# A change to a kernel

A Trainium2 kernel in raw Bass. Each change is traced through the code before it is run; then its result is given, and at the end why.

## The inputs

From the reference program:

~~~python
kernel_name = 'mk_macaron_d2_jaxref_r8_0ed636'
~~~

The reference program's inputs, by name, type and shape:

~~~text
L0_attn_x: float32 [1, 2048, 128]
L0_attn_A_log: float32 [128, 16]
L0_attn_W_B: float32 [16, 128]
L0_attn_W_C: float32 [128, 16]
L0_attn_D_skip: float32 [128]
L0_attn_log_dt: float32 [128]
L0_attn_W_in: float32 [256, 128]
L0_attn_b_in: float32 [256]
L0_attn_W_out: float32 [128, 128]
L0_attn_b_out: float32 [128]
L0_attn_ln_g: float32 [128]
L0_attn_ln_b: float32 [128]
L0_ffn_router_w: float32 [128, 8]
L0_ffn_router_b: float32 [8]
L0_ffn_expert_w: float32 [8, 128, 128]
L0_ffn_expert_b: float32 [8, 128]
L1_attn_Wq: float32 [128, 128]
L1_attn_Wk: float32 [128, 128]
L1_attn_Wv: float32 [128, 128]
L1_attn_Wo: float32 [128, 128]
L1_ffn_w1_w: float32 [512, 128]
L1_ffn_w1_s: float32 [512]
L1_ffn_w2_w: float32 [512, 128]
L1_ffn_w2_s: float32 [512]
L1_ffn_h1_w: float32 [512, 512]
L1_ffn_h1_s: float32 [512]
L1_ffn_h2_w: float32 [512, 512]
L1_ffn_h2_s: float32 [512]
L1_ffn_w3_w: float32 [128, 512]
L1_ffn_w3_s: float32 [128]
~~~

## The kernel

This version passes the check below. Parts that the changes do not touch are left out, as marked.

~~~python
import math
from contextlib import ExitStack
import numpy as np
import concourse.bass as bass
from concourse import mybir
F32 = mybir.dt.float32
F32R = mybir.dt.float32r
BF16 = mybir.dt.bfloat16
I32 = mybir.dt.int32
ALU = mybir.AluOpType
ACT = mybir.ActivationFunctionType
AX = mybir.AxisListType
P = 128
T = 2048
D = 128
NT = T // P
CH = 512
NC = T // CH
TPC = CH // P
E = 8
S = 16
HID = 512
HB = HID // P
NH = 16
DK = D // NH
G = 4
NG = NH // G
STEPS = NC * NG
EPS = 1e-5
NEG = -1e30
SCALE = 1.0 / math.sqrt(DK)
LAG = 6
PARTS = 3
PAIRS = [(a, b) for a in range(PARTS) for b in range(PARTS)]
KR = len(PAIRS) * DK
LEAD = 0.45
MR = 2
QS, PR = 4, 8
COL = {}
for _name, _n in (("ln_g", 1), ("ln_b", 1), ("b_x", 1), ("b_z", 1), ("D_skip", 1), ("log_dt", 1),
                  ("w1_s", HB), ("w2_s", HB), ("h1_s", HB), ("h2_s", HB), ("w3_s", 1), ("A_log", S)):
    COL[_name] = (sum(n for _, n in COL.values()), _n)
NCOL = sum(n for _, n in COL.values())
ROW = {}
for _name, _n in (("router_b", E), ("expert_b", E * D), ("b_out", D), ("log_dt", D), ("A_log", S * D)):
    ROW[_name] = (sum(n for _, n in ROW.values()), _n)
NROW = sum(n for _, n in ROW.values())
BIAS_N = ROW["log_dt"][0]
BIAS_ROWS = (0, 64, 96)
EBIAS = len(BIAS_ROWS)
EB_LO, EB_N = ROW["expert_b"][0], E * D + D
ANY = tuple(range(8))
SCORE, VALUE, MAXES, SIDE = (0, 1, 2), 3, (4, 5, 6), (6, 7)
FGS = 4
LOADS = PARTS
Q = 4
J2 = 2 * NT
FW = {"w1": (0, HID), "w2": (HID, HID), "h1": (2 * HID, HB * HID), "h2": (2 * HID + HB * HID, HB * HID),
      "w3": (2 * HID + 2 * HB * HID, HB * D)}
NFW = 2 * HID + 2 * HB * HID + HB * D
NFC = NFW // CH
# ... lines 62 to 74 stand in the diff
        self.fg_slot, self.fg_before, self.fg_user, self.n_fg = {}, {}, {}, 0
        self.rt_before, self.rt_user = {}, None
        self.glu_place, self.n_glu = {}, 0
        self.mlp_before, self.mlp_user = {}, {}
        self.queue_before, self.queue_last, self.tile_number, self.tiles = {}, {}, {}, []
    def add(self, stage, *args, banks=()):
        key = (stage, *args)
        self.asked.append(key)
        self.pools[key] = banks
        if stage == "expert":
            slot = (args[1] % 2, args[2] % 2)
            self.half_before[args] = self.half_slot.get(slot)
            self.half_slot[slot] = args
        if stage in ("glu", "hid", "down"):
            self.fg_slot[key] = self.n_fg % FGS
            self.fg_before[key] = self.fg_user.get(self.n_fg % FGS)
            self.fg_user[self.n_fg % FGS] = key
            self.n_fg += 1
        if stage == "glu":
            self.glu_place[key] = self.n_glu
            self.glu_place[self.n_glu] = key
            self.n_glu += 1
        if stage == "enter":
            self.mlp_before[args] = self.mlp_user.get(args[1] % 2)
            self.mlp_user[args[1] % 2] = args
        if stage == "proj2" and args[2] == 0:
            self.rt_before[args[:2]], self.rt_user = self.rt_user, args[:2]
        if stage in ("max", "score", "value", "proj2", "loadq"):
            self.queue_before[key] = self.queue_last.get(stage)
            self.queue_last[stage] = key
# ... lines 105 to 110 stand in the diff
        self.kinds[kind] = self.kinds.get(kind, 0) + 1
        self.nth[engine][key] = self.kinds[kind]
    def settle(self):
        jobs, waiting, follow = [], {}, {}
        for key in self.asked:
            for engine, ns, after, *more in stage_jobs(self, *key):
                jobs.append((engine, key, ns, after, more[0] if more else 0, more[1] if len(more) > 1 else ()))
        number = {(engine, key): i for i, (engine, key, *_) in enumerate(jobs)}
        opens = [0.0] * len(jobs)
        for i, (engine, key, _, after, *_) in enumerate(jobs):
            waiting[i] = 0
            for one in after:
                if one in number:
                    waiting[i] += 1
                    follow.setdefault(one, []).append(i)
                else:
                    opens[i] = max(opens[i], self.ended[one])
        can = {engine: [] for engine in ENGINES}
        events = [(opens[i], i) for i in range(len(jobs)) if not waiting[i]]
        events.sort()
        left, now = len(jobs), min(self.idle_at.values())
        while left:
            while events and events[0][0] <= now:
                i = events.pop(0)[1]
                can[jobs[i][0]].append(i)
            moved = False
            for engine in ENGINES:
                if self.idle_at[engine] > now:
                    continue
                for i in sorted(can[engine]):
                    _, key, ns, _, lag, gives = jobs[i]
                    banks = []
                    for pool in self.pools[key] if engine == PE else ():
                        free = [b for b in pool if b not in banks and self.free_at[b] <= now]
                        if free:
# ... lines 146 to 151 stand in the diff
                        self.free_at[b] = math.inf
                    can[engine].remove(i)
                    self.put(engine, key)
                    left -= 1
                    self.idle_at[engine] = now + ns
                    end = now + ns + lag + HOP
                    self.ended[engine, key] = end
                    for ref in gives:
                        self.free_at[self.bank[ref][0]] = end
                    for j in follow.get((engine, key), ()):
                        waiting[j] -= 1
                        opens[j] = max(opens[j], end - HOP if jobs[j][0] == engine and not lag else end)
                        if waiting[j] == 0:
                            events.append((opens[j], j))
                            events.sort()
                    moved = True
                    break
            if not moved:
                times = [t for t in [*self.idle_at.values(), *self.free_at] if now < t < math.inf] + [t for t, _ in events[:1]]
                assert times, [(e, [jobs[i][1] for i in sorted(can[e])][:4]) for e in ENGINES] + [jobs[k][:2] for k, n in waiting.items() if n][:20]
                now = min(times)
        self.asked = []
    def run(self, segment):
        for stage, args, banks in segment:
            self.add(stage, *args, banks=banks)
    def wave(self, entries):
        turn = 0
        while any(turn < start + len(segments) for start, segments in entries):
            for start, segments in entries:
                if 0 <= turn - start < len(segments):
                    self.run(segments[turn - start])
# ... lines 183 to 191 stand in the diff
        which, c = a
        if stage == "stats":
            before = {"moe1": [("in", f"x{c}")], "outer": [(GPS, ("sum", 0, c, t)) for t in range(TPC)],
                      "moe2": [(DVE, ("ssmout", c))], "mlp1": [(GPS, ("sum", 1, c, t)) for t in range(TPC)],
                      "att": [(DVE, ("out", 0, c))], "mlp2": [(DVE, ("wo", c))]}[which]
            return [(DVE, 950, before)]
        if stage == "aggr":
            outer = which == "outer"
            return [(DVE, 900 if outer else 700, [(DVE, ("stats", which, c))]), (GPS, 1200 if outer else 1100, [(DVE, key)])]
        if stage == "apply":
            return [(DVE, 1250, [(GPS, ("aggr", "outer" if which == "inner" else which, c))])]
        layer = ("mlp1", "mlp2").index(which) if which[:3] == "mlp" else None
        free = ()
        if layer is not None:
            user = plan.mlp_before.get((layer, c), plan.mlp_user.get(c % 2))
            free = [(PE, ("down", *user))] if user else []
        return [(PE, 550, [(DVE, ("apply", which, c)), ("in", "first"), *free])]
    if stage in ("logits", "bias", "top", "shift", "rank", "best", "pick", "gate"):
        n = a
        return {"logits": lambda: [(SCA, 630, [(PE, ("turn", ("moe1", "moe2")[a[0]], a[1]))], 0, [("turn", ("moe1", "moe2")[a[0]], a[1], 0)]),
                                   (PE, 1400, [(SCA, key)])],
                "bias": lambda: [(DVE, 320, [(PE, ("logits", *n))], 0, [("logits", *n, 0)])],
                "top": lambda: [(DVE, 200, [(DVE, ("bias", *n))])],
                "shift": lambda: [(DVE, 200, [(DVE, ("top", *n))]), (SCA, 300, [(DVE, key)])],
                "rank": lambda: [(DVE, 200, [(DVE, ("shift", *n))])],
                "best": lambda: [(DVE, 450, [(DVE, ("rank", *n)), (SCA, ("shift", *n))])],
                "pick": lambda: [(DVE, 350, [(DVE, ("best", *n))])],
                "gate": lambda: [(DVE, 250, [(DVE, ("pick", *n))])]}[stage]()
    if stage == "expert":
        layer, c, t = a
        before = plan.half_before[a]
        return [(PE, 2180, [(SCA, ("logits", layer, c)), ("in", "experts")] + [(SCA, ("ebias", r)) for r in range(EBIAS)]),
                (SCA, 1500, [(PE, key), (DVE, ("gate", layer, c))] + ([(GPS, ("sum", *before))] if before else [])),
                (DVE, 690, [(SCA, key)])]
    if stage == "mix":
        return [(DVE, 690, [(DVE, ("expert", *a))], 0, [("expert", *a, 0), ("expert", *a, 1)]), (GPS, 980, [(SCA, ("expert", *a))])]
    if stage == "sum":
        return [(GPS, 1000, [(DVE, ("mix", *a)), (GPS, ("mix", *a))])]
    if stage == "residual":
        return [(GPS, 3300, [(DVE, ("apply", "inner", *a))])]
    if stage in ("affine", "proj", "zgate", "bscale", "mixc", "skip", "gated", "ssmout"):
        c, = a
        return {"affine": lambda: [(SCA, 630, [(PE, ("turn", "inner", c))], 0, [("turn", "inner", c, 0)])],
                "proj": lambda: [(PE, 1750, [(SCA, ("affine", c)), ("in", "ssm")]), (SCA, 630, [(PE, key)], 0, [("proj", c, 0)])],
                "zgate": lambda: [(DVE, 700, [(PE, ("proj", c))], 0, [("proj", c, 1)]), (SCA, 630, [(DVE, key)]), (PE, 1300, [(SCA, ("proj", c))])],
                "bscale": lambda: [(DVE, 1100, [(PE, ("zgate", c)), (SCA, ("zgate", c)), (SCA, ("rate_clip",))], 0, [("zgate", c, 0)])],
                                "mixc": lambda: [(PE, 900, [(SPQ, ("regroup",))])],
                "skip": lambda: [(DVE, 760, [(PE, ("mixc", c))], 0, [("mixc", c, 0)])],
                "gated": lambda: [(DVE, 760, [(DVE, ("skip", c)), (DVE, ("bscale", c))]), (PE, 1600, [(DVE, key)] + [(SCA, ("ebias", r)) for r in range(EBIAS)])],
                "ssmout": lambda: [(DVE, 700, [(PE, ("gated", c)), (GPS, ("residual", c))], 0, [("gated", c, 0)])]}[stage]()
    powers = [(SCA, ("powers", n)) for n in range(S // 2)]
    if stage == "ebias":
        r, = a
        return [(SCA, 1200, [(DVE, ("ebias", r - 1))] if r else [("in", "rows")])] + ([(DVE, 1400, [(SCA, key)])] if r + 1 < EBIAS else [])
    if stage == "powers":
        return [(SCA, 500, [(DVE, ("rate_clip",))])]
    if stage == "krow":
        return [(PE, 950, powers), (SCA, 500, [(PE, key)], 0, [key + (0,)])]
    if stage == "reload":
        return [(SPQ, 450, [(GPS, ("lowpart", *a))], 2500)]
    if stage == "lowpart":
        n, = a
        return [(SPQ, 450, [("in", "mlp")] + ([(SPQ, ("reload", n - 2))] if n >= 2 else []), 3000), (SCA, 630, [(SPQ, key)]),
                (GPS, 1300, [(SCA, key)] + ([(DVE, ("lowpart", n - 2))] if n >= 2 else [])), (DVE, 700, [(GPS, key)])]
    simple = {"decay_exp": lambda: [(SCA, 2200, [("in", "params")]), (DVE, 200, [(SCA, key)])],
# ... lines 257 to 259 left out
              "rate_clip": lambda: [(DVE, 150, [(DVE, ("rate",))]), (PE, 400, [(DVE, ("step_clip",))]), (SCA, 200, [(PE, key)], 0, [key + (0,)])],
              "decays": lambda: [(SCA, 2000, [(DVE, ("rate",))])],
              "skew": lambda: [(SPQ, 3000, [(SCA, ("krow", q)) for q in range(S * P // CH)], 3000), (GPS, 800, powers)],
# ... lines 263 to 265 left out
              "scan": lambda: [(DVE, 750, [(SCA, ("state",)), (GPS, ("skew",))])],
# ... lines 267 to 269 left out
              "lowmax": lambda: [(DVE, 150, [(DVE, ("lowpart", n)) for n in range(NFC)]), (GPS, 2500, [(DVE, key)])],
              "lowflag": lambda: [(DVE, 150, [(GPS, ("lowmax",))])],
# ... lines 272 to 275 left out
def lows(layer, c, k):
    if k == 0:
        return [(GPS, ("keep", layer, c, o)) for o in range(HB - 1)] + [(DVE, ("keepv", layer, c))]
    return [(DVE, ("hid", layer, c, k, o)) for o in range(HB)]
def fg_given(before):
# ... lines 281 to 286 left out
    return [(GPS, ("keep", *before[1:]))] if before[3] < HB - 1 else [(DVE, ("keepv", *before[1:3]))]
def late_jobs(plan, key, *a):
    stage = key[0]
    behind = [(PE, plan.queue_before[key])] if plan.queue_before.get(key) else []
    if stage == "enter":
        turned = ("turn", ("mlp1", "mlp2")[a[0]], a[1])
        return [(SCA, 640, [("phase", 0), (PE, turned)]), (DVE, 720, [(SCA, key)], 0, [turned + (0,)])]
# ... lines 294 to 305 left out
    if stage in ("keep", "keepv"):
        layer, c, ob = (*a, HB - 1)[:3]
        made = (SCA, 640, [(DVE, ("glu", layer, c, ob))] + ([("phase", 2)] if layer else []))
        return [made, (GPS, 1300, [(SCA, key)]) if stage == "keep" else (DVE, 720, [(SCA, key)])]
# ... lines 310 to 312 left out
    if stage == "xcopy":
        return [(SCA, 640, [(PE, ("turn", "att", *a))], 0, [("turn", "att", *a, 0)])]
    if stage == "rope":
        return [(SPQ, 900, [("phase", 0)] + ([(DVE, ("proj2", a[0], 1, 1))] if a[0] >= 0 else []), 4000)]
    if stage == "ones":
        return [(SPQ, 400, [("phase", 0 if a[0] < NC // 2 else 1)], 2000)]
    if stage == "proj2":
        c, what, k = a
        before = plan.rt_before[c, what]
        return [(PE, 880, [(SCA, ("xcopy", c)), *behind]),
                (DVE, 720, [(PE, key), (SPQ, ("rope", c - 2))] + ([(GPS, ("rsplit", *before))] if before else []), 0, [key + (0,)])]
    if stage == "rsum":
        c, what = a
        return [(GPS, 1300, [(DVE, ("proj2", *a, 0)), (DVE, ("proj2", *a, 1))]),
                (SCA, 640, [(GPS, key)] + ([(SPQ, ("rsplit", c - 1, what))] if c else []))]
    if stage == "rest":
        return [(GPS, 1300, [(SCA, ("rsum", *a))])]
    if stage == "rsplit":
        return [(SCA, 640, [(GPS, ("rest", *a))]), (GPS, 1300, [(SCA, key)]), (SPQ, 400, [(GPS, key)], 3000)]
    if stage == "loadk":
        c, = a
        return [(SPQ, LOADS * 450, [(SPQ, ("rsplit", c, 1)), ("phase", 0 if c < NC // 2 else 1)], 10000)]
    if stage == "loadq":
        s, = a
        free = [(PE, ("value", s - QS, TPC * ((s - QS) // NG + 1) - 1))] if s >= QS else []
        return [(SPQ, LOADS * 450, [(SPQ, ("rsplit", s // NG, 0)), ("phase", 0 if s % QS < QS // 2 else 1)] + free, 3500)]
# ... lines 339 to 348 left out
    if stage == "rows":
        s, = a
        return [(PE, 450, [(DVE, ("tops", s))]), (DVE, 450, [(PE, key)] + ([(GPS, ("rows", s - 2))] if s >= 2 else []), 0, [key + (0,)]),
                (GPS, 1100, [(DVE, key)], 1800)]
    if stage == "score":
# ... lines 354 to 356 left out
        free = [(PE, ("value", *plan.tiles[tile - PR // G]))] if tile >= PR // G else [("phase", 1)]
        return [(PE, 4 + 0.42 * n + (59 if k >= TPC * c else 0), [(GPS, ("rows", s)), *behind] + [(SPQ, ("ones", q)) for q in range(c + 1)]),
                (SCA, 0.845 * n + 169, [(PE, key)] + free, 0, [key + (0,)])]
# ... lines 360 to 363 left out
        after = [(DVE, ("evict", s - 1))] if s and not k else []
        return [(PE, 55 + 1.86 * n, [(SCA, ("score", s, k, hh)) for hh in range(G)] + [(SCA, ("val", k // TPC)), *behind, *after])]
    if stage == "evict":
        s, = a
        return [(DVE, 690, [("phase", 1), (PE, ("value", s, TPC * (s // NG + 1) - 1))] + ([(PE, ("finish", s - 1))] if s else []))]
    if stage == "finish":
        s, = a
        c, g = divmod(s, NG)
        free = [(PE, ("ctx", c - 1))] if g == 0 and c else []
        return [(PE, 600, [(DVE, ("evict", s)), *free]), (DVE, 700, [(PE, key)], 0, [key + (0,)])]
    if stage == "ctx":
        c, = a
        free = [(PE, ("wo", c - 1))] if c else []
        return [(PE, 600, [(DVE, ("finish", NG * c + g)) for g in range(NG)] + free), (SCA, 640, [(PE, key)], 0, [key + (0,)])]
# ... lines 378 to 381 left out
def moe_steps(layer, c):
# ... lines 383 to 385 left out
    steps += [[("turn", (which, c), (ANY,))], one("logits", (ANY,)), [], one("bias"), one("top"), one("shift"),
              one("rank"), one("best"), one("pick")]
    for t in range(TPC):
        part = lambda stage, banks=(): [(stage, (layer, c, t), banks)]
        steps += [(one("gate") if t == 0 else []) + part("expert", (ANY, ANY)), part("mix"), part("sum")]
    return steps
def front_steps(c):
    one = lambda stage, banks=(): [(stage, (c,), banks)]
    steps = norm_steps("outer", c)[:2] + [[], [("apply", ("inner", c), ())], one("residual")]
    return steps + [[("turn", ("inner", c), (ANY,))], one("affine"), one("proj", (ANY, ANY)), one("zgate", (ANY,)), one("bscale")]
# ... lines 396 to 398 left out
def param_steps():
    one = lambda stage, args=(), banks=(): [(stage, args, banks)]
    steps = [one("decay_exp"), one("step_exp"), one("step_clip"), one("rate")]
    steps += [one("rate_clip", (), (ANY,)) + one("powers", (0,))] + [one("powers", (n,)) for n in range(1, S // 2)]
    steps += [one("decays")] + [one("krow", (q,), (ANY,)) for q in range(S * P // CH)]
# ... lines 404 to 412 left out
def mlp_steps(layer, c, pool, pool_in=ANY):
    part = lambda stage, *n, banks=(): [(stage, (layer, c, *n), banks)]
    which = ("mlp1", "mlp2")[layer]
    steps = norm_steps(which, c) + [[("turn", (which, c), (pool_in,))] + part("enter")]
    for ob in range(HB):
# ... lines 418 to 420 left out
        steps.append(seg + (part("keepv") if ob == HB - 1 else []))
# ... lines 422 to 425 left out
def prepare_steps(c, pool):
# ... lines 427 to 429 left out
    steps += [[("turn", ("att", c), (pool,))] + one("xcopy")]
# ... lines 431 to 446 left out
def make_plan():
# ... lines 448 to 452 left out
    plan.wave([(LAG * c, tail_steps(c) + moe_steps(1, c) + ([next(mlp[c]) for _ in range(MLP_IN - 1)] if c < 2 else [])) for c in range(NC)])
# ... lines 454 to 485 left out
    def go(steps, c, n, beside, per_step):
        for _ in range(n):
# ... lines 488 to 490 left out
            if c >= NC - 2:
                for _ in range(per_step):
                    next(beside, None)
    def mlps(steps, beside, per_step):
        for first in range(0, NC, 2):
# ... lines 496 to 498 left out
            ahead = [c for _ in range(MLP_IN) for c in (first + 2, first + 3)] if first + 2 < NC else []
            for c in cs:
                for _ in range(HB):
# ... lines 502 to 509 left out
        for _ in beside:
# ... lines 511 to 523 left out
    for s in range(STEPS):
# ... lines 525 to 528 left out
        if s == STEPS - 2:
            jobs = (next(mlp[q]) for _ in range(MLP_IN) for q in (0, 1))
# ... lines 531 to 557 left out
def build(nc, dram, out):
    plan = make_plan()
    nt, nv, na, ng, ns = (plan.nth[engine] for engine in (PE, DVE, SCA, GPS, SPQ))
    place = plan.bank
# ... lines 562 to 567 left out
    with ExitStack() as ctx:
        filled = [ctx.enter_context(nc.semaphore(f"filled{b}")) for b in range(8)]
        read = [ctx.enter_context(nc.semaphore(f"read{b}")) for b in range(8)]
        signals = ("x_in0 x_in1 x_in2 x_in3 ld_first ld_experts ld_rows ld_params ld_cols ld_idx ld_ssm ld_att ld_raw0 ld_raw1 fw_in0 fw_in1 k_out k_in y_rows regrouped "
                   "k_ones0 k_ones1 k_ones2 k_ones3 rope0 rope1 krows0 krows1 krows2 krows3 kparts0 kparts1 kparts2 kparts3 "
                   "qparts0 qparts1 qparts2 qparts3 qrows0 qrows1 qrows2 qrows3 mrows0 mrows1 mrows2 mrows3 y_out "
                   "constants cleared phase stat aggr var rstd xn topped shifted exped ranked best denom hot rdenom gates first_c last_c "
# ... lines 575 to 585 left out
        psum = ctx.enter_context(nc.psum_tensor("psum", [P, 8, CH], F32))
# ... lines 587 to 594 left out
        ident = sb("ident", [P, P])
# ... lines 596 to 640 left out
        krow = sb("krow", [1, S, 2 * P])
# ... lines 642 to 701 left out
        for key in plan.engines[SCA]:
# ... lines 703 to 708 left out
        def _(e):
            e.dma_start(X[:, tile_rows(0), :], xin[:, tile_rows(0), :]).then_inc(sem["x_in0"], 16)
            e.dma_start(ident[:], dram["ident"]).then_inc(sem["ld_first"], 16)
# ... lines 712 to 730 left out
            def skew():
                b, f = place["krow", S * P // CH - 1, 0]
                e.wait_ge(read[b], f + 1)
                e.dma_start(scratch.rearrange("s t -> (s t)").unsqueeze(0), krow[:].rearrange("p s t -> p (s t)")).then_inc(sem["k_out"], 16)
# ... lines 735 to 750 left out
            def rope_load(c):
                c += 2
                e.wait_ge(sem["phase"], 4)
# ... lines 754 to 758 left out
            def ones(c):
                e.wait_ge(sem["phase"], 4 if c < NC // 2 else 8)
# ... lines 761 to 766 left out
            def loadk(c):
                e.wait_ge(sem["phase"], 4 if c < NC // 2 else 8)
# ... lines 769 to 772 left out
            def loadq(s):
                c, g = divmod(s, NG)
                e.wait_ge(sem[f"qparts{c}"], 16 * PARTS)
                e.wait_ge(sem["phase"], 4 if s % QS < QS // 2 else 8)
# ... lines 777 to 786 left out
            does = {"skew": skew, "lowpart": raw_in, "regroup": regroup, "reload": reload, "rope": rope_load, "ones": ones, "rsplit": rsplit, "loadk": loadk, "loadq": loadq, "out": out_store}
            for stage, *args in plan.engines[SPQ]:
                does[stage](*args)
            e.wait_ge(sem["y_out"], 16 * NC)
        @block.gpsimd
        def _(e):
# ... lines 793 to 796 left out
            e.memset(krow[:], 0.0).then_inc(sem["constants"], 1)
# ... lines 798 to 802 left out
            def mix(layer, c, t):
                both = rest[:, c % 2, t % 2, 0, :]
                e.wait_ge(sem["last_c"], na["expert", layer, c, t])
# ... lines 806 to 808 left out
            def total(layer, c, t):
                other, (b0, f0), (b1, f1) = half[:, c % 2, t % 2, :], place["expert", layer, c, t, 0], place["expert", layer, c, t, 1]
# ... lines 811 to 841 left out
            def phase(n):
                e.drain().then_inc(sem["phase"], 1)
                if n == 0:
                    e.wait_ge(sem["phase"], 4)
# ... lines 846 to 868 left out
            does = {"aggr": aggr, "mix": mix, "sum": total, "residual": residual, "skew": skewed_carry, "lowpart": lowpart,
                    "lowmax": lowmax_all, "phase": phase, "keep": keep, "rsum": rsum, "rest": rest_of, "rsplit": rsplit, "rows": rows_out}
            for stage, *args in plan.engines[GPS]:
                does[stage](*args)
        @block.scalar
        def _(e):
# ... lines 875 to 888 left out
            def logits(layer, c):
                b, f = place["turn", ("moe1", "moe2")[layer], c, 0]
# ... lines 891 to 895 left out
            def expert(layer, c, t):
                (b0, f0), (b1, f1) = place["expert", layer, c, t, 0], place["expert", layer, c, t, 1]
# ... lines 898 to 907 left out
            def affine(c):
                b, f = place["turn", "inner", c, 0]
# ... lines 910 to 912 left out
            def proj(c):
                b, f = place["proj", c, 0]
                e.wait_ge(filled[b], f + 1)
                e.activation(XP[:, tokens(c)], psum[:, b, :], ACT.Identity, bias=col("b_x")).then_inc(read[b], 1)
            def zgate(c):
                b, f = place["proj", c, 1]
# ... lines 919 to 928 left out
            def rate_clip():
                b, f = place["rate_clip", 0]
# ... lines 931 to 940 left out
            def krow_out(q):
                b, f = place["krow", q, 0]
                e.wait_ge(sem["constants"], 1)
                e.wait_ge(filled[b], f + 1)
                e.activation(krow[:, 4 * q:4 * q + 4, P - 1:2 * P - 1], psum[0:1, b, :].rearrange("p (s t) -> p s t", s=4), ACT.Copy).then_inc(read[b], 1)
# ... lines 946 to 966 left out
            def phase(n):
                e.drain().then_inc(sem["phase"], 1)
            def enter(layer, c):
                b, f = place["turn", ("mlp1", "mlp2")[layer], c, 0]
                e.wait_ge(sem["phase"], 4)
# ... lines 972 to 980 left out
            def keep(layer, c, ob):
                (b, f), gk = place["glu", layer, c, ob, 1], fg_slot["glu", layer, c, ob]
                if layer == 1:
                    e.wait_ge(sem["phase"], 12)
# ... lines 985 to 1015 left out
            def xcopy(c):
                b, f = place["turn", "att", c, 0]
# ... lines 1018 to 1034 left out
            def score(s, k, hh):
# ... lines 1036 to 1039 left out
                else:
                    e.wait_ge(sem["phase"], 8)
# ... lines 1042 to 1050 left out
            does = {"ebias": split, "logits": logits, "shift": shift, "expert": expert, "affine": affine, "proj": proj, "zgate": zgate,
                    "decay_exp": decay_exp, "step_exp": step_exp, "rate_clip": rate_clip, "powers": two_powers, "decays": decays,
                    "krow": krow_out, "conv_in": conv_in, "reverse": reverse, "state": state, "conv_out": conv_out, "lowpart": rounding, "phase": phase,
                    "enter": enter, "glu": glu, "keep": keep, "keepv": keepv, "hid": hid, "down": down, "xcopy": xcopy, "rsum": rsum,
                    "rsplit": rsplit, "val": val, "score": score, "ctx": ctx_out}
            for stage, *args in plan.engines[SCA]:
                does[stage](*args)
        @block.vector
        def _(e):
# ... lines 1060 to 1105 left out
            def bias(layer, c):
                b, f = place["logits", layer, c, 0]
# ... lines 1108 to 1111 left out
            def top_logit(layer, c):
                b, f = place["logits", layer, c, 0]
# ... lines 1114 to 1137 left out
            def weigh(to, layer, c, t, k):
                b, _ = place["expert", layer, c, t, k // 4]
                return e.scalar_tensor_tensor(to, psum[:, b, tcol(k % 4)], gates[:, c, t, k:k + 1], to, ALU.mult, ALU.add)
            def expert(layer, c, t):
                n = na["expert", layer, c, t]
# ... lines 1143 to 1147 left out
            def mix(layer, c, t):
                n, (b0, _), (b1, _) = nv["expert", layer, c, t], place["expert", layer, c, t, 0], place["expert", layer, c, t, 1]
# ... lines 1150 to 1153 left out
            def zgate(c):
                b, f = place["proj", c, 1]
                e.wait_ge(filled[b], f + 1)
                e.tensor_scalar(ZS[:, tokens(c)], psum[:, b, :], col("b_z"), None, ALU.add).then_inc(read[b], 1)
            def bscale(c):
                (b, f), (bd, fd) = place["zgate", c, 0], place["rate_clip", 0]
# ... lines 1160 to 1164 left out
                e.wait_ge(sem["tanh_z"], na["zgate", c])
# ... lines 1166 to 1183 left out
            def rate_clip():
# ... lines 1185 to 1219 left out
            def phase(n):
# ... lines 1221 to 1223 left out
                e.drain().then_inc(sem["phase"], 1)
                if n == 0:
                    e.wait_ge(sem["scales"], 1)
                    e.wait_ge(sem["phase"], 4)
            def enter(layer, c):
                b, f = place["turn", ("mlp1", "mlp2")[layer], c, 0]
# ... lines 1230 to 1298 left out
            def evict(s):
                e.wait_ge(sem["phase"], 8)
# ... lines 1301 to 1304 left out
                e.tensor_copy(cu[:], psum[:, VALUE, :]).then_inc(sem["evicted"], 1)
# ... lines 1306 to 1316 left out
            does = {"stats": norm_stats, "aggr": aggr, "apply": apply, "ebias": split, "bias": bias, "top": top_logit, "shift": shift,
                    "rank": rank, "best": best, "pick": pick, "gate": gate, "expert": expert, "mix": mix, "zgate": zgate,
                    "bscale": bscale, "decay_exp": decay_exp, "step_clip": step_clip, "rate": rate, "rate_clip": rate_clip, "scan": scan,
                    "skip": skip, "gated": gated, "ssmout": ssm_out, "lowpart": lowpart, "lowmax": lowmax_all, "lowflag": lowflag,
                    "scales": scales, "phase": phase, "enter": enter, "glu": glu, "keepv": keepv, "hid": hid, "out": mlp_out,
                    "proj2": proj2, "max": largest, "tops": tops, "rows": rows_out, "evict": evict, "finish": finish, "wo": wo_out}
            for stage, *args in plan.engines[DVE]:
                does[stage](*args)
        @block.tensor
        def _(e):
            e.wait_ge(sem["ld_first"], 32)
            def turn(which, c):
                b, f = place["turn", which, c, 0]
                e.wait_ge(read[b], f)
                e.wait_ge(sem["xn"], nv["apply", which, c])
                for t in range(TPC):
                    i = e.transpose(psum[:, b, tcol(t)], xn[:, c, t, :], ident[:])
                i.then_inc(filled[b], 1)
            def logits(layer, c):
                (bt, ft), (b, f) = place["turn", ("moe1", "moe2")[layer], c, 0], place["logits", layer, c, 0]
# ... lines 1337 to 1341 left out
            def expert(layer, c, t):
# ... lines 1343 to 1345 left out
                for h in range(2):
                    b, f = place["expert", layer, c, t, h]
# ... lines 1348 to 1350 left out
            def proj(c):
                bt, ft = place["turn", "inner", c, 0]
                e.wait_ge(sem["ld_ssm"], 80)
                e.wait_ge(read[bt], ft + 1)
                for n in range(2):
                    b, f = place["proj", c, n]
                    e.wait_ge(read[b], f)
                    e.matmul(psum[:, b, :], winT[:, D * n:D * (n + 1)], XT[:, c, :], start=True, stop=True).then_inc(filled[b], 1)
            def zgate(c):
                (bx, fx), (b, f) = place["proj", c, 0], place["zgate", c, 0]
# ... lines 1361 to 1366 left out
            def rate_clip():
                b, f = place["rate_clip", 0]
# ... lines 1369 to 1371 left out
                e.matmul(psum[:, b, 0:1], meanw[:], dtc[:, 1:2], start=True, stop=True).then_inc(filled[b], 1)
            def krow_in(q):
                b, f = place["krow", q, 0]
                e.wait_ge(read[b], f)
                e.wait_ge(sem["powers"], S // 2)
                e.matmul(psum[0:1, b, :], meanw[:, 0:1], powers[:, 4 * q:4 * q + 4, 0:P], start=True, stop=True).then_inc(filled[b], 1)
            def token_rows_made():
                for c in range(NC):
                    bt, ft = place["zgate", c, 0]
                    e.wait_ge(read[bt], ft + 1)
            def conv_in():
                b, f = place["conv_in", 0]
                e.wait_ge(read[b], f)
                e.wait_ge(sem["decays"], 1)
                token_rows_made()
                for q in range(Q):
                    for g in range(S // Q):
                        i = e.matmul(psum[32 * g:32 * g + J2, b, tcol(q)], Bt[:, Q * g + q, :], decay[:, Q * g + q, :], start=True, stop=True, skip_group_check=True)
                i.then_inc(filled[b], 1)
            def reverse():
                b, f = place["reverse", 0]
                e.wait_ge(read[b], f)
                token_rows_made()
                e.matmul(psum[:, b, :], mirror[:], Bt[:].rearrange("p s j -> p (s j)"), start=True, stop=True).then_inc(filled[b], 1)
            def state():
                (b, f), (bi, fi) = place["state", 0], place["conv_in", 0]
                e.wait_ge(read[b], f)
                e.wait_ge(read[bi], fi + 1)
                for q in range(Q):
                    i = e.transpose(psum[:, b, tcol(q)], within[:, q, :], ident[:])
                i.then_inc(filled[b], 1)
            def toeplitz():
                (b, f), (br, fr) = place["toeplitz", 0], place["reverse", 0]
                e.wait_ge(read[b], f)
                e.wait_ge(sem["k_in"], 16)
                e.wait_ge(read[br], fr + 1)
                for q in range(Q):
                    for g in range(S // Q):
                        e.matmul(psum[32 * g:32 * g + J2, b, tcol(q)], BtR[:, Q * g + q, :], toep[:, Q * g + q, :], start=q == 0, stop=False, skip_group_check=True)
            def conv_out():
                b, f = place["toeplitz", 0]
                e.wait_ge(sem["scan"], 1)
                for q in range(Q):
                    for g in range(S // Q):
                        i = e.matmul(psum[32 * g:32 * g + NT, b, tcol(q)], H[:, Q * g + q, 0:NT], powers[:, Q * g + q, 1:P + 1], start=False, stop=q == Q - 1, skip_group_check=True)
                i.then_inc(filled[b], 1)
            def mixc(c):
                b, f = place["mixc", c, 0]
                e.wait_ge(read[b], f)
                e.wait_ge(sem["regrouped"], 16)
                e.matmul(psum[:, b, :], wcT[:], xmT[:, tokens(c)], start=True, stop=True).then_inc(filled[b], 1)
            def gated(c):
                b, f = place["gated", c, 0]
                e.wait_ge(read[b], f)
                e.wait_ge(sem["y2"], nv["gated", c])
                for t in range(TPC):
# ... lines 1428 to 1433 stand in the diff
                if n == 0:
                    e.wait_ge(sem["flag"], 1)
                    low["flag"] = e.alloc_register("low_part_flag")
                    e.reg_load(low["flag"], flag[0:1, 0:1])
                    low["none"] = e.alloc_register("no_low")
                    e.reg_mov(low["none"], 0)
                if n == 2:
                    e.wait_ge(sem["evicted"], STEPS)
            def product(b, pairs, dt):
                n = 2 * len(pairs)
                terms = [(act, w) for high, low_part, w in pairs for act, w in ((high, w), (low_part, w))]
                for i, (act, w) in enumerate(terms):
                    act, wt = (act, fw[:, w]) if dt is None else (act.bitcast(dt), fw[:, w].bitcast(dt))
                    m = e.matmul(psum[:, b, :], wt, act, start=i == 0, stop=i == n - 1)
                m.then_inc(filled[b], 1)
            def glu(layer, c, ob):
                (b1, f1), (b2, f2) = place["glu", layer, c, ob, 0], place["glu", layer, c, ob, 1]
                bt, ft = place["turn", ("mlp1", "mlp2")[layer], c, 0]
                e.wait_ge(sem["fw_in0"], 16 * ((NFC + 1) // 2))
                e.wait_ge(sem["fw_in1"], 16 * (NFC // 2))
                e.wait_ge(read[bt], ft + 1)
                e.wait_ge(read[b1], f1)
                e.wait_ge(read[b2], f2)
                one = [(inH[:, c % 2, :], inL[:, c % 2, :], W("w1", 0, ob))]
                two = [(inH[:, c % 2, :], inL[:, c % 2, :], W("w2", 0, ob))]
                with e.If_eq(low["flag"], low["none"]):
                    product(b1, one, None)
                    product(b2, two, None)
                with e.Else():
                    product(b1, one, F32)
                    product(b2, two, F32)
            def hid(layer, c, k, ob):
                (b, f), src = place["hid", layer, c, k, ob, 0], k - 1
                if k == 1:
                    e.wait_ge(sem["keep_low"], max(ng["keep", layer, c, o] for o in range(HB - 1)))
                    e.wait_ge(sem["keepv"], nv["keepv", layer, c])
                else:
                    e.wait_ge(sem["hid_low"], max(nv["hid", layer, c, 1, o] for o in range(HB)))
                e.wait_ge(read[b], f)
                jobs = [(hidH[:, src, c % 2, kb, :], hidL[:, src, c % 2, kb, :], W(f"h{k}", kb, ob)) for kb in range(HB)]
                with e.If_eq(low["flag"], low["none"]):
                    product(b, jobs, None)
                with e.Else():
                    product(b, jobs, F32)
            def down(layer, c):
                b, f = place["down", layer, c, 0]
                e.wait_ge(sem["hid_low"], max(nv["hid", layer, c, 2, o] for o in range(HB)))
                e.wait_ge(read[b], f)
                jobs = [(hidH[:, 0, c % 2, kb, :], hidL[:, 0, c % 2, kb, :], W("w3", kb, 0)) for kb in range(HB)]
                with e.If_eq(low["flag"], low["none"]):
                    product(b, jobs, None)
                with e.Else():
                    product(b, jobs, F32)
            def mlp_out(layer, c):
                (b, f), (bd, fd), gk = place["out", layer, c, 0], place["down", layer, c, 0], fg_slot["down", layer, c]
                e.wait_ge(read[b], f)
                e.wait_ge(read[bd], fd + 1)
                for t in range(TPC):
                    i = e.transpose(psum[:, b, tcol(t)], fg[:, gk, tcol(t)], ident[:])
                i.then_inc(filled[b], 1)
            def proj2(c, what, k):
                (b, f), (bt, ft) = place["proj2", c, what, k, 0], place["turn", "att", c, 0]
# ... lines 1496 to 1515 left out
                i.then_inc(filled[b], 1)
            def rows_in(s):
                b, f = place["rows", s, 0]
                e.wait_ge(read[b], f)
                e.wait_ge(sem["mneg"], nv["tops", s])
                for t in range(TPC):
                    i = e.transpose(psum[:, b, :].bitcast(BF16)[0:MR * G, tcol(t)], mneg[:, s % 2, t, :, :].rearrange("p m h -> p (m h)"), identb[:])
                i.then_inc(filled[b], 1)
            def score(s, k, hh):
                (b, f), (c, g) = place["score", s, k, hh, 0], divmod(s, NG)
                lo, h, diag = max(0, k - TPC * c) * P, G * g + hh, k >= TPC * c
                if (k, hh) == (0, 0):
                    e.wait_ge(sem[f"mrows{s % QS}"], 16 * MR * (s // QS + 1))
                    for n in range(c + 1):
                        e.wait_ge(sem[f"k_ones{n}"], 16)
                e.wait_ge(read[b], f)
                i = e.matmul(psum[:, b, lo:CH], ks[k // TPC][:, h, tcol(k % TPC)], qs[s % QS][:, hh, lo:CH], start=True, stop=not diag)
                if diag:
                    i = e.matmul(psum[:, b, lo:lo + P], identb[:], mask_kq[:], start=False, stop=True)
                i.then_inc(filled[b], 1)
            def value(s, k):
                b, (c, g) = VALUE, divmod(s, NG)
                lo, last = max(0, k - TPC * c) * P, k == TPC * (c + 1) - 1
                if k == 0 and s:
                    e.wait_ge(sem["evicted"], s)
                if k % TPC == 0:
                    bv, fv = place["val", k // TPC, 0]
                    e.wait_ge(read[bv], fv + 1)
                for hh in range(G):
                    bx, fx = place["score", s, k, hh, 0]
                    e.wait_ge(read[bx], fx + 1)
                    slot = prob_slot(s, k, hh)
                    i = e.matmul(psum[32 * hh:32 * hh + DK + 1, b, lo:CH], vaug[:, k, G * g + hh, :], prob[:, slot, lo:CH],
                                 start=k == 0, stop=last, skip_group_check=True)
                i.then_inc(sem["value"], 1)
            def finish(s):
                b, f = place["finish", s, 0]
                e.wait_ge(read[b], f)
                e.wait_ge(sem["evicted"], s + 1)
                for t in range(TPC):
                    i = e.transpose(psum[:, b, tcol(t)], cu[:, tcol(t)], ident[:])
                i.then_inc(filled[b], 1)
            def ctx_in(c):
                b, f = place["ctx", c, 0]
                e.wait_ge(read[b], f)
                for g in range(NG):
                    bf, ff = place["finish", NG * c + g, 0]
                    e.wait_ge(read[bf], ff + 1)
                for t in range(TPC):
                    i = e.transpose(psum[:, b, tcol(t)], cx[:, t, :], ident[:])
                i.then_inc(filled[b], 1)
            def wo_in(c):
                (b, f), (bx, fx) = place["wo", c, 0], place["ctx", c, 0]
                e.wait_ge(read[b], f)
                e.wait_ge(read[bx], fx + 1)
# ... lines 1571 to 1577 stand in the diff
            for stage, *args in plan.engines[PE]:
                does[stage](*args)
def kernel(**inputs):
    import ml_dtypes
    import concourse.bacc as bacc
    from concourse.bass_utils import run_bass_kernel_spmd as run
    a = {k: np.asarray(v) for k, v in inputs.items()}
    c = np.ascontiguousarray
    arrays = {}
    arrays["x"] = c(a["L0_attn_x"].reshape(T, D))
    arrays["ident"] = np.eye(P, dtype=np.float32)
    sel = np.zeros((P, P))
    sel[list(BIAS_ROWS)] = 1
    arrays["partsel"] = sel.astype(ml_dtypes.bfloat16)
    arrays["mirror"] = c(np.eye(P, dtype=np.float32)[::-1])
    arrays["identb"] = np.eye(P).astype(ml_dtypes.bfloat16)
    upper = np.triu(np.ones((P, P)), 1) * NEG
    arrays["mask_qk"] = upper.astype(ml_dtypes.bfloat16)
    arrays["mask_kq"] = c(upper.T).astype(ml_dtypes.bfloat16)
    arrays["revidx"] = np.tile(np.arange(E, 0, -1, dtype=np.float32), TPC)[None]
    arrays["steps"] = np.arange(0, P + 1, dtype=np.float32)[None]
    arrays["back"] = np.arange(P - 1, -1, -1, dtype=np.float32)[:, None]
    arrays["ones"] = np.ones((1, NH * CH), ml_dtypes.bfloat16)
    arrays["router_w"] = a["L0_ffn_router_w"]
    arrays["expert_wT"] = c(a["L0_ffn_expert_w"].transpose(1, 0, 2).reshape(D, E * D))
    vec = lambda v: v.reshape(-1, P).T
    arrays["cols"] = c(np.concatenate([
        vec(a["L0_attn_ln_g"]), vec(a["L0_attn_ln_b"]), vec(a["L0_attn_b_in"]), vec(a["L0_attn_D_skip"]), vec(a["L0_attn_log_dt"]),
        vec(a["L1_ffn_w1_s"]), vec(a["L1_ffn_w2_s"]), vec(a["L1_ffn_h1_s"]), vec(a["L1_ffn_h2_s"]), vec(a["L1_ffn_w3_s"]),
        a["L0_attn_A_log"]], axis=1))
    arrays["rows"] = c(np.concatenate([
        a["L0_ffn_router_b"], a["L0_ffn_expert_b"].reshape(-1), a["L0_attn_b_out"], a["L0_attn_log_dt"],
        a["L0_attn_A_log"].T.reshape(-1)])[None])
    arrays["W_inT"] = c(a["L0_attn_W_in"].T)
    arrays["W_outT"] = c(a["L0_attn_W_out"].T)
    arrays["W_BT"] = c(a["L0_attn_W_B"].T)
    arrays["W_CT"] = c(a["L0_attn_W_C"].T)
    swap = np.arange(D) ^ 1
    wq, wk = a["L1_attn_Wq"], a["L1_attn_Wk"]
    arrays["wide"] = c(np.stack([wq.T, wq[swap].T, wk.T, wk[swap].T, a["L1_attn_Wv"].T]))
    arrays["WoT"] = c(a["L1_attn_Wo"].T)
    blocks = lambda w: w.T.reshape(-1, P, w.shape[0]).transpose(1, 0, 2).reshape(P, -1)
    arrays["mlp_w"] = c(np.concatenate([blocks(a[f"L1_ffn_{n}_w"]) for n in ("w1", "w2", "h1", "h2", "w3")], axis=1))
    freq = (np.float32(1.0) / np.float32(10000.0) ** (np.arange(0, DK, 2, dtype=np.float32) / np.float32(DK))).astype(np.float32)
    angle = (np.arange(T, dtype=np.float32)[None, :] * freq[:, None]).astype(np.float32)
    cos, sin = np.cos(angle).astype(np.float32), np.sin(angle).astype(np.float32)
    cos8, sin8 = np.repeat(cos, 2, axis=0), np.stack([-sin, sin], axis=1).reshape(DK, T)
    arrays["rope"] = c(np.stack([np.tile(cos8, (NH, 1)), np.tile(sin8, (NH, 1))]))
    nc = bacc.Bacc("TRN2", target_bir_lowering=False, num_devices=1)
    dram, fed = {}, {}
    for name, v in arrays.items():
        fed[f"in_{name}"] = v
        dram[name] = nc.dram_tensor(f"in_{name}", v.shape, mybir.dt.from_np(v.dtype), kind="ExternalInput").ap()
    out = nc.dram_tensor("out", (1, T, D), F32, kind="ExternalOutput").ap()
    build(nc, dram, out)
    r = run(nc, [fed], core_ids=[0])
    return r.results[0]["out"]
~~~

## The check

Each version is built for the chip and then run in the instruction-level simulator with its race detector on. The run must end, and the outputs must be finite and agree with the reference within bounds. A version can fail by a data race, a semaphore race, a deadlock, NaN or inf, wrong values, a read of memory that it has not written, or a refusal by the build. The simulator fills memory that was never written with NaN and refuses most reads of bytes that still belong to an earlier tile.

## Change 1, to the kernel above

~~~diff
--- before.py
+++ after.py
@@ -62,13 +62,14 @@
 PE, DVE, SCA, GPS, SPQ = "tensor", "vector", "scalar", "gpsimd", "sync"
 ENGINES = (PE, DVE, SCA, GPS, SPQ)
 HOP = 90
+FILL, FILL_GAP = 110, 800
 LANDING = {"x0": 5, "x1": 12, "x2": 16, "x3": 17, "first": 6, "experts": 12, "rows": 11, "params": 18, "cols": 11, "ssm": 20, "mlp": 25}
 class Plan:
     def __init__(self):
         self.asked, self.bank, self.pools = [], {}, {}
         self.engines = {engine: [] for engine in ENGINES}
         self.nth = {engine: {} for engine in ENGINES}
-        self.kinds = {}
+        self.kinds, self.filler = {}, []
         self.fills, self.free_at = [0] * 8, [0.0] * 8
         self.idle_at, self.ended = {engine: 0.0 for engine in ENGINES}, {("in", name): 1000.0 * us for name, us in LANDING.items()}
         self.half_before, self.half_slot = {}, {}
@@ -105,6 +106,16 @@
         if stage == "score" and args[:2] not in self.tile_number:
             self.tile_number[args[:2]] = len(self.tiles)
             self.tiles.append(args[:2])
+    def fill(self, until):
+        gap = until - self.idle_at[PE]
+        count = int((gap - 150) * (1.0 if gap < 2000 else 0.8) / FILL)
+        free = [b for b in range(8) if self.free_at[b] <= self.idle_at[PE]]
+        if gap >= FILL_GAP and self.idle_at[PE] and free:
+            key = ("keep_clock", len(self.filler), count)
+            b = min(free, key=lambda b: self.free_at[b])
+            self.bank[key + (0,)] = (b, self.fills[b])
+            self.filler.append(key)
+            self.put(PE, key)
     def put(self, engine, key):
         self.engines[engine].append(key)
         kind = (engine, key[0])
@@ -146,6 +157,8 @@
                             banks.append(min(free, key=lambda b: self.free_at[b]))
                     if engine == PE and len(banks) < len(self.pools[key]):
                         continue
+                    if engine == PE:
+                        self.fill(now)
                     for n, b in enumerate(banks):
                         self.bank[key + (n,)] = (b, self.fills[b])
                         self.fills[b] += 1
@@ -183,9 +196,12 @@
             turn += 1
     def barrier(self, n):
         self.settle()
+        over = max(self.idle_at[engine] for engine in (PE, DVE, SCA, GPS)) + HOP
+        self.fill(over)
+        self.idle_at[PE] = max(self.idle_at[PE], over - HOP)
         for engine in (PE, DVE, SCA, GPS):
             self.put(engine, ("phase", n))
-        self.ended["phase", n] = max(self.idle_at[engine] for engine in (PE, DVE, SCA, GPS)) + HOP
+        self.ended["phase", n] = over
 def stage_jobs(plan, stage, *a):
     key = (stage, *a)
     if stage in ("stats", "aggr", "apply", "turn"):
@@ -1428,6 +1444,11 @@
                     e.matmul(psum[:, b, tcol(t)], partsel[:], ebparts[:, E * D:E * D + D], start=True, stop=False)
                     i = e.matmul(psum[:, b, tcol(t)], YT[:, c, tcol(t)], woutT[:], start=False, stop=True)
                 i.then_inc(filled[b], 1)
+            def keep_clock(n, count):
+                b, f = place["keep_clock", n, count, 0]
+                e.wait_ge(read[b], f)
+                for _ in range(count):
+                    e.matmul(psum[:, b, 0:P], ident[:], ident[:], start=True, stop=True)
             low = {}
             def phase(n):
                 e.drain().then_inc(sem["phase"], 1)
@@ -1571,7 +1592,7 @@
                 for t in range(TPC):
                     i = e.matmul(psum[:, b, tcol(t)], cxT[:, tcol(t)], wo[:], start=True, stop=True)
                 i.then_inc(filled[b], 1)
-            does = {"turn": turn, "logits": logits, "expert": expert, "proj": proj, "zgate": zgate, "rate_clip": rate_clip, "krow": krow_in,
+            does = {"turn": turn, "keep_clock": keep_clock, "logits": logits, "expert": expert, "proj": proj, "zgate": zgate, "rate_clip": rate_clip, "krow": krow_in,
                     "conv_in": conv_in, "reverse": reverse, "state": state, "toeplitz": toeplitz, "conv_out": conv_out, "mixc": mixc, "gated": gated, "phase": phase,
                     "glu": glu, "hid": hid, "down": down, "out": mlp_out, "proj2": proj2, "val": val, "max": largest, "rows": rows_in,
                     "score": score, "value": value, "finish": finish, "ctx": ctx_in, "wo": wo_in}
~~~

### Trace

1. The diff, hunk by hunk.
 - Constants `FILL, FILL_GAP = 110, 800`, and a list `self.filler`.
 - `Plan.fill(until)`: measures the idle span of PE, picks a bank from `range(8)` using `free_at`, stores `(b, self.fills[b])` under `("keep_clock", n, count, 0)`, and puts the job on PE. It raises neither `fills` nor `free_at`.
 - `settle`: calls `self.fill(now)` before each PE job.
 - `barrier`: computes `over` first, fills up to it, and moves `idle_at[PE]`.
 - Tensor engine: `keep_clock` waits on `read[b]` and issues `count` matmuls of `ident` by `ident` into `psum[:, b, 0:P]`, with no increment.
 - `does` gains the name.

2. Names and operands. The key `("keep_clock", n, count)` plus `(0,)` matches `place["keep_clock", n, count, 0]`. `plan.engines[PE]` gives `stage, *args` with args `n, count`, which fits the function. `ident` is `[P, P]` in SBUF. It is loaded by the DMA that increments `ld_first`, and PE begins with `e.wait_ge(sem["ld_first"], 32)`. The output is 128 fp32 columns in one bank, so it is legal for TensorE. The smallest count comes from gap 800: (800-150)/110 = 5. At gap 2000 the factor is 0.8: 1850*0.8/110 = 13. No negative count arises, and `self.idle_at[PE]` being zero skips the first gap.

3. Can a filler destroy an ordinary bank? Take a bank with 3 fills, the last one released at plan time 5000, and PE idle since 5200. The filler stores f = 3 and waits `read[b] >= 3`, so the third reader has completed. The next real fill also gets f = 3, since `fills` was not raised, waits for the same value and starts with `start=True`. PE matmuls complete in program order, so real data lands after the filler. A bank held between fill and release has `free_at` = inf and is excluded. The pair toeplitz and conv_out shares one place, which stays at inf until its release. For banks that go through `place`, this closes with `e.wait_ge(read[b], f)`.

4. Can the filler wait for ever? The condition `free_at[b] <= idle_at[PE]` means the releasing reader was already scheduled, with everything it depends on, before this PE position. The plan order is a topological order, so `read[b]` reaches f without later PE work. There is no cycle here. The semaphore has only the bank's readers as incrementers, and no increment is added, so no semaphore race appears either.

5. Barrier. `over` equals the old expression taken before `idle_at[PE]` is moved, and the maximum is unchanged by raising PE to `over - HOP`. The filler precedes `("phase", n)`, so the PE drain covers it.

6. Does every PSUM user go through `free_at` and `read`? `value(s, k)` does not: it has `b, (c, g) = VALUE, divmod(s, NG)`, with VALUE = 3. It takes no `place` for that bank, waits no `read[3]` for it, and ends with `i.then_inc(sem["value"], 1)`. Its plan entry is `[(PE, 55 + 1.86 * n, [...])]`, with no released bank. `evict` reads `psum[:, VALUE, :]` and increments `sem["evicted"]`. Its plan entry has lag and `gives` absent as well. If value had been given bank 3 through a pool, nothing printed would release it. The handover to later users is instead the line in PE `phase`: `if n == 2: e.wait_ge(sem["evicted"], STEPS)`. So during attention the plan holds bank 3 as free while it holds an accumulation. Whether left-out lines of `make_plan` set `free_at[3]` cannot be seen. The printed parts give no sign of it, and the old code had no need for it, because the pools there are SCORE, MAXES and SIDE.

7. Which bank does the filler choose in attention? It takes `min(free, key=free_at)`. Banks 0, 1, 2 turn over with scores, and 4 to 7 with maxima and side work. Bank 3's `free_at` stays at its last use before attention. Once the others have been reused, bank 3 is the oldest and is picked. Its stored f is the old `fills[3]`, already reached, so `wait_ge(read[3], f)` passes at once.

8. Does a gap of at least 800 occur? In steady state the scores and value of a k step cost SCA 4*(0.845*512+169) = 2406 ns, and PE 4*219+1007 = 1883 ns, before PE's maxima, so single gaps are likely a few hundred ns at most. Step ends differ. For s = 31 the last value ends, then HOP 90, evict 690, HOP 90, and only then `finish(31)` opens: 870 ns, above 800. No score remains to fill it. MLP input work may be queued beside it (`if s == STEPS - 2`), so this gap is not certain, but DVE work queued before evict would lengthen it. The following finish to ctx (700+180) and ctx to wo (640+180) also exceed 800, though bank 3 is already evicted then.

9. Run the gap before `finish(31)`. The PE order is value(31, 15), keep_clock with count int(720/110) = 6 on bank 3, finish(31). `finish` waits `evicted >= 32`, but keep_clock stands before that wait. The filler issues right behind the last value matmul, while DVE starts `tensor_copy(cu[:], psum[:, VALUE, :])` once the value semaphore arrives. Nothing orders the PE write to bank 3, columns 0 to 127, against that read. The Trainium skill's PSUM page says a TensorE write and a VectorE read in one bank and quadrant at once raise a collision, and the hardware does not arbitrate.

10. The same holds at any earlier step end where a filler falls between value(s, last) and PE's first wait that covers evict(s), which comes in finish(s) or at the latest with `e.wait_ge(sem["evicted"], s)` in value(s+1, 0). A filler between value(s, k) and value(s, k+1) is ordered on PE, but its `start=True` overwrites columns 0 to 127 of partial sums, giving wrong finite numbers. That damage would be seen only at the final comparison, while the race detector reports during the run.

11. Weighing. Ordinary banks, counts, names and waits hold. The weak access is the filler write into bank 3, which is guarded by `read[3]` although its occupant is tracked by `value` and `evicted`. The open points are the unseen scheduler lines and whether a long gap falls at an evict. A race between keep_clock and evict is expected to be met first, with overwritten sums ranked behind it.

Verdict before the run: it fails with a data race (chance of passing: 27 in 100).

### Result

The version produced NaN or inf.

~~~text
NonfiniteError: rl_135 has 4064 nonfinite elements, 24.8046875%
~~~

## Trying a fix

Steps 6, 7 and 10 found it: `keep_clock` overwrites unfinished sums in bank 3. But `ident` leaves zero denominators except column 32*hh+8 in each row 32*hh+8. Likely division by zero explains 127*G*DK = 4064 of 128*128 elements, 24.8046875%, in `rl_135`. Exclude `VALUE` at bank choice.

~~~diff
--- before.py
+++ after.py
@@ -110,5 +110,5 @@
         gap = until - self.idle_at[PE]
         count = int((gap - 150) * (1.0 if gap < 2000 else 0.8) / FILL)
-        free = [b for b in range(8) if self.free_at[b] <= self.idle_at[PE]]
+        free = [b for b in range(8) if b != VALUE and self.free_at[b] <= self.idle_at[PE]]
         if gap >= FILL_GAP and self.idle_at[PE] and free:
             key = ("keep_clock", len(self.filler), count)
~~~

No filler can enter bank 3, so neither the partial sums nor the read by `evict` is touched. The other banks shown go through `place`, with their last reader covered by `read[b]` before the filler. Fewer banks may mean fewer fillers, and no count or semaphore value is added. The remaining risk is a left-out user of another bank that reads beyond its `read` increment. Chance of passing: 88 in 100.

The patched version passed the check.

The run confirms that keeping `keep_clock` out of bank 3 cures the fault in the simulator; the patched version was not run on a chip. It does not show which gap held the harmful filler, and the division remains likely, since its lines are left out. The barrier's fillers are covered too, because `barrier` calls the same `fill`. Given up is bank 3 as a filler bank outside attention as well, where its users go through `place`.

## Why change 1 failed

A matmul with `start=True` overwrites its output, so no job outside the group may issue one into a bank and quadrant whose sums are still being added to, nor over sums that are still to be read. The four heads of `value` share bank 3 because each writes its own quadrant, but the filler writes all four. Before the change, the program order of the `value` matmuls and the `value`, `evicted` and `phase` counts guarded attention's use of bank 3, and no other job was likely given it then. A chip would be harmed: by the PSUM page of the Trainium skill a first matmul also clears the bits of the whole bank in the quadrants it writes.

The trace in hindsight. Steps 6 and 7 found the right bank and the useless guard. Step 10 went wrong in one phrase, "giving wrong finite numbers": it assumed that the content written was harmless. The ninth row of `psum[32 * hh:32 * hh + DK + 1, ...]` likely feeds a division. With `lo = max(0, k - TPC * c) * P`, matmuls after k = TPC*c never refill columns 0 to 127 in that step.

Step 10 also missed that `start=True` clears the bits of the whole bank, so a following `value` matmul with `start=False` would overwrite the columns above 127 that it writes, instead of adding. Its claim that the damage would be seen only at the final comparison was wrong too: 4064 elements at 24.8046875% mean that 16384 elements were read, while `out` holds T * D = 262144, so the message names another tensor.

Steps 8 and 9 also misnumbered the last step: `STEPS = NC * NG` is 4 * 4 = 16, so it is s = 15, with value(15, 15), finish(15) and a wait for `evicted` at 16; there is no s = 31. The gap of 870 ns does not depend on that number.

Step 11 put the race first, relying on step 9's filler running beside `evict`. Such a pair would be unordered, but the message names none. The patched version has neither fault, since no filler enters bank 3.

To carry over. When filler matmuls borrow a PSUM bank that a planner calls free, look for users that bypass the planner's bank record, and work out what the filler's actual values do to the rows read later, divisors above all.
